# Pre-norm attention plus mixture-of-experts feed-forward with shared and routed experts

A Trainium2 kernel in raw Bass, and a series of changes to it. Each change is traced through the code, then its result is given.

The kernel normalises the tokens, chooses two experts per token in `route_block`, runs shared and routed experts through `feed_forward`, and adds attention in `attention_block`. `feed_forward` works in rounds of U products. PE computes `up`, ACT applies Silu and rounds each product into `p_hi`, DVE forms the product and the remainder `p_lo`, and PE's `down` consumes both 4 products later from rings of 8 slots. In `attention_block` the gpsimd engine gathers the routed rows by index and sums them with the base rows and the attention output. Every engine runs its own queue, `feed_forward` and `attention_block` unroll the first and last rounds around a `Fori`, and counting semaphores order the queues against each other.

## The inputs

The reference program's inputs, by name, type and shape:

~~~text
L0_attn_x: float32 [16, 512, 128]
L0_attn_ln_g: float32 [128]
L0_attn_ln_b: float32 [128]
L0_attn_Wq: float32 [128, 128]
L0_attn_bq: float32 [128]
L0_attn_Wk: float32 [128, 128]
L0_attn_bk: float32 [128]
L0_attn_Wv: float32 [128, 128]
L0_attn_bv: float32 [128]
L0_ffn_router_w: float32 [8, 128]
L0_ffn_expert_bias: float32 [8]
L0_ffn_w1: float32 [8, 256, 128]
L0_ffn_w3: float32 [8, 256, 128]
L0_ffn_w2: float32 [8, 128, 256]
L0_ffn_sw1: float32 [2, 256, 128]
L0_ffn_sw3: float32 [2, 256, 128]
L0_ffn_sw2: float32 [2, 128, 256]
~~~

## The kernel

This version passes the check below. Parts that the changes do not touch are left out, as marked.

~~~python
from contextlib import ExitStack
import concourse.bass as bass
from concourse import mybir
F32 = mybir.dt.float32
F32R = mybir.dt.float32r
U32 = mybir.dt.uint32
ALU = mybir.AluOpType
ACT = mybir.ActivationFunctionType
AX_X = mybir.AxisListType.X
P = 128
EPS = 1e-5
TERMS = 4
GROUP = 4
HI_SLOTS_Q = (0, 1)
LO_SLOT_Q = 2
HI_SLOTS_K = (0, 2)
LO_SLOT_K = 1
SHIFT_SLOT = 3
PROBS_RING = 4
TOP_K = 2
BANKS = 3
FAR_BELOW = -3.0e38
def prenorm_attention_moe(nc, x, vecs, wqkv, experts, router, router_bias, rank, tile_no, tri, ident_in, out):
    B, T, D = x.shape
    E = router.shape[1]
    NE = experts.shape[1]
    HID = experts.shape[2] // 3
    NB = T // P
    TB = B * NB
    HC = HID // P
    HEADS = 16
    DH = D // HEADS
    GROUPS = HEADS // GROUP
    SCALE = float(DH) ** -0.5
    ROWS = DH * TERMS
    G_ALL = B * GROUPS
    TILES = (TOP_K * B * T + E * (T - 1)) // T
    assert D == P and ROWS * GROUP == P and T == 512 and B % 2 == 0 and GROUPS == 4 and NB == 4
    assert tile_no.shape[0] >= TILES >= B
    def scratch(name, shape):
        return nc.dram_tensor(name, shape, F32, kind="Internal").ap()
# ... lines 42 to 45 left out
    with ExitStack() as outer:
        def keep(name, shape, dt):
            return outer.enter_context(nc.sbuf_tensor(name, shape, dt))
# ... lines 49 to 59 left out
def attention_block(nc, env):
    vecs, wqkv, out = (env[k] for k in ("vecs", "wqkv", "out"))
    B, T, D, NB, NE, HID, DH, HEADS, GROUPS, ROWS, G_ALL, SCALE = (
# ... lines 63 to 65 left out
    LAST_PREP = B - 2
    with ExitStack() as ctx:
        def sb(name, shape, dt):
            return ctx.enter_context(nc.sbuf_tensor(name, shape, dt))
        def sem(name):
            return ctx.enter_context(nc.semaphore(name))
# ... lines 72 to 75 left out
        wp_lo = sb("wp_lo", [P, 3, D], F32R)
        xn = sb("xn_tile", [P, 2, NB, D], F32)
        xa = sb("xa", [P, NB, D], F32)
        r2 = sb("r2_tile", [P, NB], F32)
        slot = sb("slot_tile", [P, TOP_K, NB], U32)
        pick = sb("pick_tile", [P, TOP_K, NB], F32)
        routed = sb("routed", [P, TOP_K, NB, D], F32)
        base = sb("base", [P, 2, NB, D], F32)
        total = sb("total", [P, 2, NB, D], F32)
        xaT = sb("xaT", [P, T], F32)
        xaT_hi = sb("xaT_hi", [P, T], F32R)
        xaT_lo = sb("xaT_lo", [P, T], F32R)
        qT = sb("qT", [P, T], F32)
        kT = sb("kT", [P, T], F32)
        vT = sb("vT", [P, T], F32)
        q_terms = sb("q_terms", [P, 2, TERMS, T], F32R)
        k_terms = sb("k_terms", [P, 2, TERMS, T], F32R)
        q_stack = sb("q_stack", [P, GROUPS, GROUP, T], F32R)
        k_stack = sb("k_stack", [P, GROUPS, T], F32R)
        v_one = sb("v_one", [P, 2, NB, HEADS, DH + 1], F32)
        maxima = sb("maxima", [P, 2, GROUP * NB], F32)
        shift = sb("shift", [GROUP * NB, 2, P], F32R)
        probs = sb("probs", [P, PROBS_RING, GROUP, T], F32)
        oT = sb("oT", [P, T], F32)
        recip = sb("recip", [P, NB, GROUP], F32)
        fence = sb("fence", [P, 1], F32)
        attn = sb("attn", [P, 2, NB, D], F32)
        ps_scores = ctx.enter_context(nc.psum_tensor("ps_scores", [P, BANKS, T], F32))
        ps_scoresT = ctx.enter_context(nc.psum_tensor("ps_scoresT", [P, BANKS, T], F32))
        ps_out = ctx.enter_context(nc.psum_tensor("ps_out", [P, T], F32))
        ps_misc = ctx.enter_context(nc.psum_tensor("ps_misc", [P, T], F32))
        params_loaded = sem("params_loaded")
        consts_ready = sem("consts_ready")
        pool_consts = sem("pool_consts")
        xn_loaded = [sem("xn_loaded0"), sem("xn_loaded1")]
        r2_taken = sem("r2_taken")
        xa_ready = sem("xa_ready")
        picked = sem("picked")
        gathered = [sem("gathered0"), sem("gathered1")]
        base_loaded = [sem("base_loaded0"), sem("base_loaded1")]
        total_step = sem("total_step")
        total_stored = [sem("total_stored0"), sem("total_stored1")]
        misc_filled = sem("misc_filled")
        misc_emptied = sem("misc_emptied")
        xa_hi_ready = sem("xa_hi_ready")
        xa_lo_ready = sem("xa_lo_ready")
        hi_terms = sem("hi_terms")
        lo_terms = sem("lo_terms")
        stacks_loaded = [sem(f"stacks_loaded{g}") for g in range(GROUPS)]
        scores_ready = sem("scores_ready")
        maxima_ready = sem("maxima_ready")
# ... lines 127 to 132 left out
        PARAM_DMAS = 2
        TOTAL = TOP_K + 3
        USES = 2 * GROUPS + 5
        block = ctx.enter_context(nc.Block())
        LEAD_USES = 10
        PREP_BEFORE = (0, 1, 2, 4)
        def misc_before(b, g):
            if not isinstance(b, int):
                return b * USES + (LEAD_USES + 2 * g - 1 + PREP_BEFORE[g])
            G = b * GROUPS + g
# ... lines 143 to 150 left out
        def use_m(b, g):
            return misc_before(b, g)
        def use_t(b, g):
            last = isinstance(b, int) and b == B - 1 and g == GROUPS - 1
            return misc_before(b, g) + (0 if last else 1)
        def use_prep(b, g, n):
            first = isinstance(b, int) and b == 0 and g == 0
            return misc_before(b, g) + (1 if first else 2) + n
        def use_of(kind, n):
            lead = {"xa": 0, "q": 1, "k": 2, "v": 3, "vt": 4}[kind]
# ... lines 161 to 168 left out
        def bank(g, par, k):
            ring = 2 * GROUPS * GROUP * NB
            at = (par * GROUPS + g) * GROUP * NB + k
            if at >= BANKS:
                return at % BANKS, BANKS
            last = max(v for v in range(ring) if v % BANKS == at)
            return at, at + ring - last
        def batches(eng, body):
            body(0, 0)
            body(1, 1)
            with eng.Fori(1, B // 2 - 1) as pair:
                body(pair * 2, 0)
                body(pair * 2 + 1, 1)
            body(B - 2, 0)
            body(B - 1, 1)
        def at_start(b, g=0):
            return isinstance(b, int) and b == 0 and g == 0
        def at_end(b, g=3):
            return isinstance(b, int) and b == B - 1 and g == GROUPS - 1
        def prepares(b):
            return not isinstance(b, int) or b < LAST_PREP
        def has_next(b):
            return not isinstance(b, int) or b < B - 1
        def half(b, par):
            return b // 2 if isinstance(b, int) else (b - par) // 2
        @block.sync
        def _(sp):
# ... lines 196 to 230 left out
            load_base(0, 0)
            sp.wait_ge(pool_consts, 2)
            for g in range(GROUPS):
                load_stacks(0, 0, g, None)
            load_shift(0, 0, LEAD_USES)
            def body(b, par):
                for g in range(GROUPS):
                    G = b * GROUPS + g
                    if g == 0 and prepares(b):
                        load_xn(b + 2, par)
                    if not at_end(b, g):
                        load_shift((g + 1) % GROUPS, (g + 1) % 2, use_m(b, g) + 1)
                    if g == 1 and has_next(b):
                        load_base(b + 1, 1 - par)
                    if g == 2 and not (isinstance(b, int) and b == 0):
                        store_total(b - 1, 1 - par)
                    if has_next(b):
                        load_stacks(b + 1, 1 - par, g, (G + 1) * (GROUP * NB))
            batches(sp, body)
            store_total(B - 1, (B - 1) % 2)
            for stored in total_stored:
                sp.wait_ge(stored, 8 * B)
        @block.gpsimd
        def _(pool):
            pool.memset(q_stack[:, :, :, :].bitcast(F32), 0.0).then_inc(pool_consts, 1)
            pool.memset(fence[:, :], 0.0)
            pool.memset(q_terms[:, :, SHIFT_SLOT, :].bitcast(F32), 0.0)
            pool.memset(k_terms[:, :, SHIFT_SLOT, :].bitcast(F32), 1.0).then_inc(pool_consts, 1)
            def wide(v):
                return v.rearrange("p (n o) -> p n o", o=1).broadcast_to([P, NB, D])
            def take_r2(n):
                pool.tensor_copy(r2[:, :], r2_all[:, bass.ds(n * NB, NB)]).then_inc(r2_taken, 1)
            def scale_xn(n, par):
                pool.wait_ge(r2_taken, n + 1)
                if not (isinstance(n, int) and n == 0):
                    pool.wait_ge(misc_filled, use_of("xa", n - 1) + 1)
                pool.wait_ge(xn_loaded[par], (half(n, par) + 1) * 16)
                pool.tensor_tensor(xa[:, :, :], xn[:, par], wide(r2[:, :]), ALU.mult).then_inc(xa_ready, 1)
            def take_picks(n):
                for k in range(TOP_K):
                    pool.tensor_copy(slot[:, k, :], slots[k][:, bass.ds(n * NB, NB)]).then_inc(picked, 1)
                    pool.tensor_copy(pick[:, k, :], picks[k][:, bass.ds(n * NB, NB)]).then_inc(picked, 1)
            def gather(n):
                pool.wait_ge(picked, n * (2 * TOP_K) + 2 * TOP_K)
                pool.tensor_tensor(fence[:, :], fence[:, :], fence[:, :], ALU.mult)
                for k in range(TOP_K):
                    for t in range(NB):
                        pool.indirect_dma_start(routed[:, k, t, :], None, routed_dram,
                                                bass.IndirectOffsetOnAxis(ap=slot[:, k, t:t + 1], axis=0)
                                                ).then_inc(gathered[k], 16)
            def add_up(n, par):
                step = n * TOTAL
                for k in range(TOP_K):
                    pool.wait_ge(gathered[k], n * (16 * NB) + 16 * NB)
                    pool.tensor_tensor(routed[:, k], routed[:, k], wide(pick[:, k, :]), ALU.mult).then_inc(total_step, 1)
                pool.wait_ge(base_loaded[par], (half(n, par) + 1) * 16)
                if not (isinstance(n, int) and n < 2):
                    pool.wait_ge(total_stored[par], half(n, par) * 16)
                pool.wait_ge(total_step, step + TOP_K)
                pool.tensor_tensor(total[:, par], routed[:, 0], routed[:, 1], ALU.add).then_inc(total_step, 1)
                pool.wait_ge(total_step, step + (TOP_K + 1))
                pool.tensor_tensor(total[:, par], total[:, par], base[:, par], ALU.add).then_inc(total_step, 1)
                last = misc_before(B - 1, GROUPS - 1) + 2 if isinstance(n, int) and n == B - 1 else use_t(n + 1, 0) + 1
                pool.wait_ge(misc_emptied, last)
                pool.wait_ge(total_step, step + (TOP_K + 2))
                pool.tensor_tensor(total[:, par], total[:, par], attn[:, par], ALU.add).then_inc(total_step, 1)
            def split_xa(n):
                pool.wait_ge(xa_hi_ready, n + 1)
                if not (isinstance(n, int) and n == 0):
                    pool.wait_ge(misc_filled, use_of("v", n - 1) + 1)
# ... lines 301 to 316 left out
            def body(b, par):
                if not (isinstance(b, int) and b == 0):
                    take_picks(b - 1)
                if prepares(b):
                    take_r2(b + 2)
                if not (isinstance(b, int) and b == 0):
                    gather(b - 1)
                if prepares(b):
                    scale_xn(b + 2, par)
                if not (isinstance(b, int) and b == 0):
                    add_up(b - 1, 1 - par)
                if prepares(b):
                    split_xa(b + 2)
                    split_qk(b + 2, par)
# ... lines 331 to 335 left out
        def _(pe):
# ... lines 337 to 339 left out
            def turn_blocks(use, src):
                begin(use)
                for t in range(NB):
                    last = pe.transpose(ps_misc[:, t * P:(t + 1) * P], src[:, t, :], ident[:, :])
                last.then_inc(misc_filled, 1)
            def prep(kind, n):
                use = use_of(kind, n)
# ... lines 347 to 401 left out
            def body(b, par):
                for g in range(GROUPS):
                    G = b * GROUPS + g
                    ahead = not isinstance(b, int) or G + 2 < G_ALL
                    pe.wait_ge(shift_loaded, G * (16 * GROUP) + 16 * GROUP)
                    if ahead:
                        g2 = (g + 2) % GROUPS
                        pe.wait_ge(stacks_loaded[g2], (b + (1 + (g + 2) // GROUPS)) * 80)
                    for m in range(NB):
                        for k in range(m * GROUP, (m + 1) * GROUP):
                            scoresT(G, g, par, k)
                            if ahead:
                                scores(G + 2, g2, par if g < 2 else 1 - par, k)
                        if m > 0:
                            values(G, g, par, m - 1)
                        elif not at_start(b, g):
                            values(G - 1, (g - 1) % GROUPS, par if g else 1 - par, NB - 1)
                        if m == 0 and not at_end(b, g):
                            turn_maxima(use_m(b, g), G + 1, (g + 1) % 2)
                        if m == 1 and not at_start(b, g):
                            turn_output(use_t(b, g), G - 1)
                        if m == 2 and g == 0 and has_next(b):
                            prep("vt", b + 1)
                        if m >= 2 and g and prepares(b):
                            kind = {(1, 3): "xa", (2, 2): "q", (2, 3): "k", (3, 2): "v"}.get((g, m))
                            if kind:
                                prep(kind, b + 2)
# ... lines 429 to 432 left out
        def _(act):
            act.wait_ge(params_loaded, 16 * PARAM_DMAS)
            act.wait_ge(consts_ready, 3)
            def empty(kind, n):
                use = use_of(kind, n)
                act.wait_ge(misc_filled, use + 1)
                first = isinstance(n, int) and n == 0
                if kind == "xa":
                    if not first:
                        act.wait_ge(xa_lo_ready, n)
                    op = act.activation(xaT[:, :], ps_misc[:, :], ACT.Identity, bias=vec[:, 1:2], scale=vec[:, 0:1])
                elif kind == "q":
                    if not first:
                        act.wait_ge(lo_terms, n * 2 - 1)
                    op = act.activation(qT[:, :], ps_misc[:, :], ACT.Identity, bias=bq_scaled[:, :], scale=SCALE)
                elif kind == "k":
                    if not first:
                        act.wait_ge(lo_terms, n * 2)
                    op = act.activation(kT[:, :], ps_misc[:, :], ACT.Identity, bias=vec[:, 3:4])
# ... lines 452 to 468 left out
            def body(b, par):
                for g in range(GROUPS):
                    G = b * GROUPS + g
                    for k in range(GROUP * NB):
                        m, j = k // GROUP, k % GROUP
                        act.wait_ge(scoresT_ready, G * 16 + (k + 1))
                        if j == 0 and not (isinstance(b, int) and G * NB + m < PROBS_RING):
                            act.wait_ge(pv_done, G * NB + (m + 1 - PROBS_RING))
                        act.activation(probs[:, m, j, :], ps_scoresT[:, bank(g, par, k)[0], :], ACT.Exp).then_inc(probs_ready, 1)
                        if k == 5 and not at_start(b, g):
                            read_output(G - 1)
                        if g == 0 and k == 13 and has_next(b):
                            place_values(b + 1, 1 - par)
                        if prepares(b):
                            kind = {(2, 1): "xa", (2, 9): "q", (3, 1): "k", (3, 13): "v"}.get((g, k))
                            if kind:
                                empty(kind, b + 2)
# ... lines 486 to 488 left out
        def _(dve):
# ... lines 490 to 493 left out
            dve.wait_ge(consts_ready, 2)
            dve.tensor_scalar(bq_scaled[:, :], vec[:, 2:3], SCALE, None, ALU.mult)
            dve.tensor_tensor(wp_lo[:, :, :], wp_raw[:, :, :], wp_hi[:, :, :].bitcast(F32),
                              ALU.subtract).then_inc(consts_ready, 1)
# ... lines 498 to 515 left out
            def make_shift(use, par):
                dve.wait_ge(misc_filled, use + 1)
                dve.tensor_scalar(shift[:, par, :], ps_misc[0:GROUP * NB, 0:P], -1.0, None,
                                  ALU.mult).then_inc(misc_emptied, 1)
            def finish_output(use, G, g, par, b_before=None):
                dve.wait_ge(misc_filled, use + 1)
# ... lines 522 to 529 left out
                rb = recip[:, :, :].rearrange("p n (j o) -> p n j o", o=1).broadcast_to([P, NB, GROUP, DH])
                dve.tensor_tensor(dst, o[:, :, :, 0:DH], rb, ALU.mult).then_inc(misc_emptied, 1)
            for n in range(2):
                round_xa(n)
# ... lines 534 to 539 left out
            def body(b, par):
                for g in range(GROUPS):
                    G = b * GROUPS + g
                    ahead = not isinstance(b, int) or G + 2 < G_ALL
                    for k in range(GROUP * NB):
                        if ahead:
                            take_maxima(G + 2, (g + 2) % GROUPS, par if g < 2 else 1 - par, k)
                        if k == 4 and not at_end(b, g):
                            make_shift(use_m(b, g), (g + 1) % 2)
                        if k == 9 and not at_start(b, g):
                            finish_output(use_t(b, g), G - 1, (g - 1) % GROUPS, par if g else 1 - par, b - 1)
                        if prepares(b):
                            if (g, k) == (2, 2):
                                round_xa(b + 2)
                            if (g, k) == (2, 14):
                                round_terms("q", b + 2, par)
                            if (g, k) == (3, 4):
                                round_terms("k", b + 2, par)
            batches(dve, body)
            finish_output(misc_before(B - 1, GROUPS - 1) + 1, G_ALL - 1, GROUPS - 1, (B - 1) % 2)
def route_block(nc, env):
    x, experts, router, router_bias, rank, tile_no, tri, ident_in = (
        env[k] for k in ("x", "experts", "router", "router_bias", "rank", "tile_no", "tri", "ident_in"))
    B, T, D, NB, TB, E, NE, HID, TILES = (env[k] for k in ("B", "T", "D", "NB", "TB", "E", "NE", "HID", "TILES"))
    weights_dram, slots_dram, ident, xn, r2, picks, slots, tile_expert = (
        env[k] for k in ("weights_dram", "slots_dram", "ident", "xn", "r2", "picks", "slots", "tile_expert"))
    CHUNK = 4
    CHUNKS = B // CHUNK
    CB = CHUNK * NB
    with ExitStack() as ctx:
        def sb(name, shape, dt=F32):
            return ctx.enter_context(nc.sbuf_tensor(name, shape, dt))
        def sem(name):
            return ctx.enter_context(nc.semaphore(name))
# ... lines 574 to 593 left out
        ps_turn = ctx.enter_context(nc.psum_tensor("ps_turn", [P, 2, T], F32))
        ps_logits = ctx.enter_context(nc.psum_tensor("ps_logits", [P, TB, E], F32))
        ps_within = ctx.enter_context(nc.psum_tensor("ps_within", [P, TB, E], F32))
        ps_counts = ctx.enter_context(nc.psum_tensor("ps_counts", [P, TB, E], F32))
# ... lines 598 to 616 left out
        PARAMS = 6
        STEP_DIFF = 12
        STEP_PICKED = 14
        @block.sync
        def _(sp):
            for n in range(B):
                sp.dma_start(xn[:, n * NB:(n + 1) * NB, :],
                             x[n].rearrange("(n p) d -> p n d", p=P)).then_inc(x_loaded[n], 16)
                if n == 1:
                    sp.dma_start(ident[:, :], ident_in).then_inc(params, 16)
                    sp.dma_start(w_router[:, :], router).then_inc(params, 16)
                    sp.dma_start(bias8[:, :], router_bias.partition_broadcast(P)).then_inc(params, 16)
                    sp.dma_start(rank8[:, :], rank.partition_broadcast(P)).then_inc(params, 16)
                    sp.dma_start(numbers[:, :], tile_no[0:TILES].partition_broadcast(P)).then_inc(params, 16)
                    sp.dma_start(before[:, :], tri).then_inc(params, 16)
            for e in range(2):
                sp.dma_start(w_raw[:, e, :], experts[:, e, :]).then_inc(w_raw_loaded[e], 16)
            sp.wait_ge(consts, 2)
            for i in range(TILES):
                sp.dma_start(slots_dram[i * T:(i + 1) * T].rearrange("(p n) d -> p n d", p=P),
                             zeros[:, :, :]).then_inc(zeroed, 16)
            for e in range(NE):
                sp.wait_ge(w_lo_ready, e + 1)
                sp.dma_start(weights_dram[e], w_split[:, e % 2].bitcast(F32)).then_inc(w_stored[e % 2], 16)
                if e + 2 < NE:
                    sp.dma_start(w_raw[:, e % 2, :], experts[:, e + 2, :]).then_inc(w_raw_loaded[e % 2], 16)
            sp.wait_ge(zeroed, 16 * TILES)
            for stored in w_stored:
                sp.wait_ge(stored, 8 * NE)
        @block.gpsimd
        def _(pool):
# ... lines 648 to 652 left out
            def coefficients(c):
# ... lines 654 to 658 left out
                for n, (dst, a, b, op) in enumerate((
                        (ve, var, eps, ALU.add), (r, ve, half_, ALU.pow), (mr, mean, r, ALU.mult),
                        (bias, mr, minus, ALU.mult), (vr, var, r, ALU.mult), (vrr, vr, r, ALU.mult),
                        (ve2, vrr, eps, ALU.add), (r2[:, t], ve2, half_, ALU.pow))):
                    pool.tensor_tensor(dst, a, b, op).then_inc(coef_step, 1)
# ... lines 664 to 673 left out
        def _(pe):
            def logits(n):
                pe.wait_ge(xnT_ready, n + 1)
                for t in range(NB):
                    mm = pe.matmul(ps_logits[:, n * NB + t, :], xnT[:, n % 2, t * P:(t + 1) * P],
                                   w_router[:, :], start=True, stop=True)
                mm.then_inc(logits_done, 1)
            pe.wait_ge(params, 16 * PARAMS)
            for n in range(B):
                pe.wait_ge(normed, (n + 1) * NB)
                if n >= 2:
                    pe.wait_ge(xnT_ready, n - 1)
                for t in range(NB):
                    mm = pe.transpose(ps_turn[:, n % 2, t * P:(t + 1) * P], xn[:, n * NB + t, :], ident[:, :])
                mm.then_inc(turned, 1)
                if n:
                    logits(n - 1)
            logits(B - 1)
            pe.wait_ge(step, STEP_PICKED)
            flat = wide_tiles[10][:, :, :].rearrange("p t e -> p (t e)")
            pe.matmul(ps_within[:, :, :].rearrange("p t e -> p (t e)"), before[:, :], flat, start=True, stop=True)
            pe.matmul(ps_counts[:, :, :].rearrange("p t e -> p (t e)"), ones[:, :], flat,
                      start=True, stop=True).then_inc(counted, 1)
        @block.scalar
        def _(act):
            def round_weights(e):
                act.wait_ge(w_raw_loaded[e % 2], 16 * (e // 2 + 1))
                if e >= 2:
                    act.wait_ge(w_stored[e % 2], 16 * (e // 2))
                act.activation(w_split[:, e % 2, 0, :], w_raw[:, e % 2, :], ACT.Copy).then_inc(w_hi_ready, 1)
            for n in range(B):
                act.wait_ge(turned, n + 1)
                if n >= 2:
                    act.wait_ge(logits_done, n - 1)
                act.activation(xnT[:, n % 2, :], ps_turn[:, n % 2, :], ACT.Copy).then_inc(xnT_ready, 1)
            for e in range(2):
                round_weights(e)
            act.wait_ge(step, STEP_DIFF)
            act.activation(token_tiles[5][:, :], token_tiles[4][:, :], ACT.Exp).then_inc(exp_ready, 1)
            for e in range(2, NE):
                round_weights(e)
        @block.vector
        def _(dve):
# ... lines 717 to 726 left out
            def normalise(n):
                dve.wait_ge(coef_step, n // CHUNK * 8 + 4)
                for t in range(n * NB, (n + 1) * NB):
                    dve.tensor_scalar(xn[:, t, :], xn[:, t, :], coef[:, 1, t:t + 1], coef[:, 3, t:t + 1],
                                      ALU.mult, ALU.add).then_inc(normed, 1)
            for c in range(CHUNKS + 1):
                for n in range(c * CHUNK, (c + 1) * CHUNK):
# ... lines 734 to 739 left out
            def by_token(v):
                return v.rearrange("p (t o) -> p t o", o=1).broadcast_to([P, v.shape[1], E])
# ... lines 742 to 745 left out
            m1, k1, m2, k2, diff, e, total, s1, s2 = (v[:, :] for v in token_tiles)
            count, tiles, tiles_upto, tiles_before, first = (v[:, :] for v in expert_tiles)
            w1, w2 = (v[:, :] for v in picks)
            dve.wait_ge(params, 16 * PARAMS)
# ... lines 750 to 752 left out
            steps = [
                lambda: dve.tensor_tensor(logits, ps_logits[:, :, :], by_expert(bias8[:, :]), ALU.add),
                lambda: dve.tensor_reduce(m1, logits, AX_X, ALU.max),
                lambda: dve.tensor_tensor(eq1, logits, by_token(m1), ALU.is_equal),
                lambda: dve.tensor_tensor(key1, eq1, by_expert(rank8[:, :]), ALU.mult),
                lambda: dve.tensor_reduce(k1, key1, AX_X, ALU.max),
                lambda: dve.tensor_tensor(sel1, key1, by_token(k1), ALU.is_equal),
                lambda: dve.scalar_tensor_tensor(out=rest, in0=sel1, scalar=FAR_BELOW, in1=logits,
                                                 op0=ALU.mult, op1=ALU.add),
                lambda: dve.tensor_reduce(m2, rest, AX_X, ALU.max),
                lambda: dve.tensor_tensor(eq2, rest, by_token(m2), ALU.is_equal),
                lambda: dve.tensor_tensor(key2, eq2, by_expert(rank8[:, :]), ALU.mult),
                lambda: dve.tensor_reduce(k2, key2, AX_X, ALU.max),
                lambda: dve.tensor_tensor(diff, m2, m1, ALU.subtract),
# ... lines 767 to 769 left out
                lambda: dve.reciprocal(w1, total),
                lambda: dve.tensor_tensor(w2, e, w1, ALU.mult),
            ]
            steps += [lambda e_=e_: scan(upto[:, :, e_], one, ps_counts[:, :, e_], 0.0, ALU.mult, ALU.add)
                      for e_ in range(E)]
            steps += [
                lambda: dve.tensor_scalar(count, upto[:, TB - 1, :], 1.0 / T, None, ALU.mult),
                lambda: dve.tensor_tensor(more_than[:, :, :],
                                          count.rearrange("p (e o) -> p e o", o=1).broadcast_to([P, E, B]),
                                          numbers[:, 0:B].rearrange("p (o n) -> p o n", o=1).broadcast_to([P, E, B]),
                                          ALU.is_gt),
                lambda: dve.tensor_reduce(tiles, more_than[:, :, :], AX_X, ALU.add),
                lambda: scan(tiles_upto, ones[:, 0:E], tiles, 0.0, ALU.mult, ALU.add),
                lambda: dve.tensor_tensor(tiles_before, tiles_upto, tiles, ALU.subtract),
                lambda: dve.tensor_scalar(first, tiles_before, float(T), None, ALU.mult),
                lambda: dve.tensor_tensor(earlier, upto, ps_counts[:, :, :], ALU.subtract),
                lambda: dve.tensor_tensor(place, earlier, ps_within[:, :, :], ALU.add),
                lambda: dve.tensor_tensor(place_all, place, by_expert(first), ALU.add),
                lambda: dve.tensor_tensor(slot1, place_all, sel1, ALU.mult),
                lambda: dve.tensor_tensor(slot2, place_all, sel2, ALU.mult),
                lambda: dve.tensor_reduce(s1, slot1, AX_X, ALU.add),
                lambda: dve.tensor_reduce(s2, slot2, AX_X, ALU.add),
# ... lines 792 to 805 left out
def shared_block(nc, env):
    B, E = env["B"], env["E"]
# ... lines 808 to 814 left out
    NB = env["NB"]
    def tokens(n):
        return xn[:, bass.ds(n * NB, NB), :]
    def residual(n):
        src = x[n] if isinstance(n, int) else x[bass.ds(n, 1)].rearrange("o t d -> (o t) d")
        return src.rearrange("(n p) d -> p n d", p=P)
    def result(n):
        return base_dram[n] if isinstance(n, int) else base_dram[bass.ds(n, 1)].rearrange("o p n d -> (o p) n d")
    feed_forward(nc, env, "s", B, 2, tokens, result, residual=residual, meanwhile=scatter)
def routed_block(nc, env):
    slots_dram, routed_dram, T = (env[k] for k in ("slots_dram", "routed_dram", "T"))
    def rows(dram):
        return lambda n: dram[bass.ds(n * T, T)].rearrange("(n p) d -> p n d", p=P)
    feed_forward(nc, env, "t", env["TILES"], 1, rows(slots_dram), rows(routed_dram), by_tile=True)
def feed_forward(nc, env, name, rounds, per_round, tokens, result, residual=None, meanwhile=None, by_tile=False):
    T, D, NB, E, NE, HID, HC, TILES = (env[k] for k in ("T", "D", "NB", "E", "NE", "HID", "HC", "TILES"))
    weights_dram, ident, tile_expert = (env[k] for k in ("weights_dram", "ident", "tile_expert"))
    RING = 8
    U = per_round * HC
    R = RING // U
    LAG = 4
    SPLIT = 2
    D_LAG = LAG // U
    W_RING = 4 if by_tile else 1
    assert LAG % U == 0 and RING % U == 0 and SPLIT <= U and (not by_tile or R == W_RING)
    with ExitStack() as ctx:
        def sb(label, shape, dt):
            return ctx.enter_context(nc.sbuf_tensor(f"{name}_{label}", shape, dt))
        def sem(label):
            return ctx.enter_context(nc.semaphore(f"{name}_{label}"))
        def ps(label, shape):
            return ctx.enter_context(nc.psum_tensor(f"{name}_{label}", shape, F32))
# ... lines 847 to 849 left out
        x_lo = sb("x_lo", [P, 2, T], F32R)
        gate = sb("gate", [P, RING, T], F32)
        prod = sb("prod", [P, RING, T], F32)
        p_hi = sb("p_hi", [P, RING, T], F32R)
        p_lo = sb("p_lo", [P, RING, T], F32R)
        res = sb("res", [P, 2, NB, D], F32)
        yT = sb("yT", [P, T], F32)
        y_out = sb("y_out", [P, 2, NB, D], F32)
        ps_h1 = ps("ps_h1", [P, 2, T])
        ps_h3 = ps("ps_h3", [P, 2, T])
        ps_y = ps("ps_y", [P, 2, T])
        ps_in = ps("ps_in", [P, T])
        ps_out = ps("ps_out", [P, T])
        w_loaded = [sem(f"w_loaded{n}") for n in range(W_RING)]
        xt_loaded = [sem("xt_loaded0"), sem("xt_loaded1")]
        res_loaded = [sem("res_loaded0"), sem("res_loaded1")]
        x_turned = sem("x_turned")
        x_hi_ready = sem("x_hi_ready")
        x_lo_ready = sem("x_lo_ready")
        h1_ready = sem("h1_ready")
        h3_ready = sem("h3_ready")
        gate_ready = sem("gate_ready")
        prod_ready = sem("prod_ready")
        p_hi_ready = sem("p_hi_ready")
        p_lo_ready = sem("p_lo_ready")
        down_done = sem("down_done")
        yT_ready = sem("yT_ready")
        y_turned = sem("y_turned")
        y_ready = sem("y_ready")
        y_stored = [sem("y_stored0"), sem("y_stored1")]
        scattered = sem("scattered")
        block = ctx.enter_context(nc.Block())
        def each_round(eng, body, first=-1):
            last = rounds - R - rounds % R
            for n in range(first, R):
                body(n, n % R)
            with eng.Fori(1, last // R) as turn:
                for q in range(R):
                    body(turn * R + q, q)
            for n in range(last, rounds + D_LAG + 1):
                body(n, n % R)
        def exists(n):
            return not isinstance(n, int) or 0 <= n < rounds
        def later(n, k):
            return not isinstance(n, int) or n >= k
        def times(n, q, ring):
            return n // ring + 1 if isinstance(n, int) else (n - q % ring) // ring + 1
        @block.sync
        def _(sp):
            def load_tokens(n, q):
                if later(n, 2):
                    sp.wait_ge(x_turned, n - 1)
                sp.dma_start(xt[:, q % 2], tokens(n)).then_inc(xt_loaded[q % 2], 16)
            def load_residual(n, q):
                if later(n, 2):
                    sp.wait_ge(y_ready, n - 1)
                sp.dma_start(res[:, q % 2], residual(n)).then_inc(res_loaded[q % 2], 16)
            def load_weights(n, q):
                if later(n, W_RING):
                    sp.wait_ge(down_done, (n - (W_RING - 1)) * U)
                e = sp.value_load(tile_expert[0:1, bass.ds(n, 1)], min_val=0, max_val=E - 1)
                sp.dma_start(w[:, q, 0].bitcast(F32),
                             weights_dram[bass.ds(e, 1)].rearrange("o p k c -> (o p) k c")).then_inc(w_loaded[q], 16)
            if not by_tile:
                for e in range(E, NE):
                    sp.dma_start(w[:, 0, e - E].bitcast(F32), weights_dram[e]).then_inc(w_loaded[0], 16)
            def body(n, q):
                if exists(n + 2):
                    load_tokens(n + 2, (q + 2) % R)
                if by_tile and exists(n + 2):
                    load_weights(n + 2, (q + 2) % R)
                if residual and exists(n - D_LAG):
                    load_residual(n - D_LAG, (q - D_LAG) % R)
                done = n - 1 - D_LAG
                if exists(done):
                    sp.wait_ge(y_ready, done + 1)
                    sp.dma_start(result(done), y_out[:, (q - 1 - D_LAG) % 2]).then_inc(y_stored[(q - 1 - D_LAG) % 2], 16)
            each_round(sp, body, -2)
            for k, stored in enumerate(y_stored):
                sp.wait_ge(stored, 16 * ((rounds + 1 - k) // 2))
        if meanwhile:
            @block.gpsimd
            def _(pool):
                meanwhile(pool, scattered)
        @block.tensor
        def _(pe):
            def turn_in(n, q):
                pe.wait_ge(xt_loaded[q % 2], times(n, q, 2) * 16)
                if later(n, 1):
                    pe.wait_ge(x_lo_ready, n)
                for t in range(NB):
                    mm = pe.transpose(ps_in[:, t * P:(t + 1) * P], xt[:, q % 2, t, :], ident[:, :])
                mm.then_inc(x_turned, 1)
            def turn_out(n):
                pe.wait_ge(yT_ready, n + 1)
                if later(n, 1):
                    pe.wait_ge(y_ready, n)
                for t in range(NB):
                    mm = pe.transpose(ps_out[:, t * P:(t + 1) * P], yT[:, t * P:(t + 1) * P], ident[:, :])
                mm.then_inc(y_turned, 1)
            def up(n, q, u):
                e, hc = u // HC, u % HC
                N = n * U + u
# ... lines 953 to 964 left out
            def down(n, q, u):
# ... lines 966 to 970 left out
                w_hi, w_lo = (w[:, q % W_RING, e, k, cols] for k in range(2))
                bank, r = ps_y[:, q % 2, :], (q * U + u) % RING
                pe.matmul(bank, w_hi, p_hi[:, r, :], start=(u == 0), stop=False)
                pe.matmul(bank, w_hi, p_lo[:, r, :], start=False, stop=False)
                pe.matmul(bank, w_lo, p_hi[:, r, :], start=False, stop=(u == U - 1)).then_inc(down_done, 1)
            def body(n, q):
                if exists(n + 1):
                    turn_in(n + 1, (q + 1) % R)
                for u in range(U):
                    if exists(n):
                        up(n, q, u)
                    if u == U - 1 and exists(n - 1 - D_LAG):
                        turn_out(n - 1 - D_LAG)
                    if exists(n - D_LAG):
                        down(n - D_LAG, (q - D_LAG) % R, u)
            if not by_tile:
                pe.wait_ge(w_loaded[0], 16 * (NE - E))
            each_round(pe, body)
        @block.scalar
        def _(act):
            def round_x(n, q):
                act.wait_ge(x_turned, n + 1)
                if later(n, 2):
                    act.wait_ge(h3_ready, (n - 1) * U)
                act.activation(x_hi[:, q % 2, :], ps_in[:, :], ACT.Copy).then_inc(x_hi_ready, 1)
            def silu(n, q, u):
                N = n * U + u
                act.wait_ge(h1_ready, N + 1)
                if not (isinstance(N, int) and N < RING):
                    act.wait_ge(prod_ready, N - (RING - 1))
                act.activation(gate[:, (q * U + u) % RING, :], ps_h1[:, u % 2, :], ACT.Silu).then_inc(gate_ready, 1)
            def round_product(N, r):
                act.wait_ge(prod_ready, N + 1)
                if not (isinstance(N, int) and N < RING):
                    act.wait_ge(down_done, N - (RING - 2))
                act.activation(p_hi[:, r, :], prod[:, r, :], ACT.Copy).then_inc(p_hi_ready, 1)
            def read_y(n, q):
                act.wait_ge(down_done, n * U + U)
                if later(n, 1):
                    act.wait_ge(y_turned, n)
                act.activation(yT[:, :], ps_y[:, q % 2, :], ACT.Copy).then_inc(yT_ready, 1)
            def body(n, q):
                for u in range(U):
                    if exists(n):
                        silu(n, q, u)
                    if u == 0 and exists(n + 1):
                        round_x(n + 1, (q + 1) % R)
                    if u == 0 and exists(n - 1 - D_LAG):
                        read_y(n - 1 - D_LAG, (q - 1 - D_LAG) % R)
                    N = n * U + (u - SPLIT)
                    if not isinstance(n, int) or 0 <= N < rounds * U:
                        round_product(N, (q * U + u - SPLIT) % RING)
            each_round(act, body)
        @block.vector
        def _(dve):
            def split_x(n, q):
                dve.wait_ge(x_hi_ready, n + 1)
                dve.tensor_tensor(x_lo[:, q % 2, :], ps_in[:, :], x_hi[:, q % 2, :].bitcast(F32),
                                  ALU.subtract).then_inc(x_lo_ready, 1)
            def multiply(n, q, u):
                N = n * U + u
                r = (q * U + u) % RING
                dve.wait_ge(gate_ready, N + 1)
                dve.wait_ge(h3_ready, N + 1)
                if not (isinstance(N, int) and N < RING):
                    dve.wait_ge(p_lo_ready, N - (RING - 1))
                dve.tensor_tensor(prod[:, r, :], ps_h3[:, u % 2, :], gate[:, r, :], ALU.mult).then_inc(prod_ready, 1)
            def split_product(N, r):
                dve.wait_ge(p_hi_ready, N + 1)
                if not (isinstance(N, int) and N < RING):
                    dve.wait_ge(down_done, N - (RING - 2))
                dve.tensor_tensor(p_lo[:, r, :], prod[:, r, :], p_hi[:, r, :].bitcast(F32),
                                  ALU.subtract).then_inc(p_lo_ready, 1)
            def finish(n, q):
                dve.wait_ge(y_turned, n + 1)
                if later(n, 2):
                    dve.wait_ge(y_stored[q % 2], (times(n, q, 2) - 1) * 16)
                src = ps_out[:, :].rearrange("p (n d) -> p n d", d=D)
                if residual:
                    dve.wait_ge(res_loaded[q % 2], times(n, q, 2) * 16)
                    dve.tensor_tensor(y_out[:, q % 2], src, res[:, q % 2], ALU.add).then_inc(y_ready, 1)
                else:
                    dve.tensor_copy(y_out[:, q % 2], src).then_inc(y_ready, 1)
            def body(n, q):
                for u in range(U):
                    if exists(n):
                        multiply(n, q, u)
                    if u == 0 and exists(n + 1):
                        split_x(n + 1, (q + 1) % R)
                    N = n * U + (u - SPLIT)
                    if not isinstance(n, int) or 0 <= N < rounds * U:
                        split_product(N, (q * U + u - SPLIT) % RING)
                    if u == U - 1 and exists(n - 1 - D_LAG):
                        finish(n - 1 - D_LAG, (q - 1 - D_LAG) % R)
            each_round(dve, body)
def kernel(**inputs):
    import numpy as np
    import concourse.bacc as bacc
    from concourse.bass_utils import run_bass_kernel_spmd as run
    a = {k.replace("L0_attn_", "a_").replace("L0_ffn_", "f_"): np.asarray(v) for k, v in inputs.items()}
    x = np.ascontiguousarray(a["a_x"])
    D = x.shape[2]
    def first_layer(w):
        return w.transpose(2, 0, 1)
# ... lines 1075 to 1093 left out
    for name, v in laid.items():
        v = np.ascontiguousarray(v)
        arrays[f"{name}_dram"] = v
        args.append(nc.dram_tensor(f"{name}_dram", v.shape, mybir.dt.from_np(v.dtype), kind="ExternalInput").ap())
    args.append(nc.dram_tensor("out_dram", x.shape, F32, kind="ExternalOutput").ap())
# ... lines 1099 to 1102 left out
~~~

## The check

Each version is built for the chip and then run in the instruction-level simulator with its race detector on. The run must end, and the outputs must be finite and agree with the reference within bounds. A version can fail by a data race (a PSUM bank conflict among them), a semaphore race, a deadlock, NaN or inf, wrong values, a read of memory that it has not written, or a refusal by the build. The simulator fills memory that was never written with NaN and refuses most reads of bytes that still belong to an earlier tile.

## Change 1, to the kernel above

~~~diff
--- before.py
+++ after.py
@@ -881,9 +881,9 @@
         block = ctx.enter_context(nc.Block())
         def each_round(eng, body, first=-1):
             last = rounds - R - rounds % R
-            for n in range(first, R):
+            for n in range(first, 2 * R):
                 body(n, n % R)
-            with eng.Fori(1, last // R) as turn:
+            with eng.Fori(2, last // R) as turn:
                 for q in range(R):
                     body(turn * R + q, q)
             for n in range(last, rounds + D_LAG + 1):
@@ -1002,7 +1002,7 @@
             def round_product(N, r):
                 act.wait_ge(prod_ready, N + 1)
                 if not (isinstance(N, int) and N < RING):
-                    act.wait_ge(down_done, N - (RING - 2))
+                    act.wait_ge(down_done, N - (RING - 1))
                 act.activation(p_hi[:, r, :], prod[:, r, :], ACT.Copy).then_inc(p_hi_ready, 1)
             def read_y(n, q):
                 act.wait_ge(down_done, n * U + U)
@@ -1038,7 +1038,7 @@
             def split_product(N, r):
                 dve.wait_ge(p_hi_ready, N + 1)
                 if not (isinstance(N, int) and N < RING):
-                    dve.wait_ge(down_done, N - (RING - 2))
+                    dve.wait_ge(down_done, N - (RING - 1))
                 dve.tensor_tensor(p_lo[:, r, :], prod[:, r, :], p_hi[:, r, :].bitcast(F32),
                                   ALU.subtract).then_inc(p_lo_ready, 1)
             def finish(n, q):
~~~

The change runs the first 2 * R rounds of each_round unrolled, starts the Fori at 2, and lowers the down_done count awaited in round_product and split_product from N - (RING - 2) to N - (RING - 1). Two things are to be checked: whether each round is issued exactly once on every engine, and whether the down_done wait covers the last matmul reading the p_hi and p_lo slots being overwritten.

With RING = 8, `R == W_RING` makes U = 2, R = 4 in the routed block, so HC = 2, and U = 4, R = 2 in the shared one. Every engine queue of the four goes through `each_round`. `Fori(1, last // R)` opened with turn 1, rounds R to 2 * R - 1. The Python loop now issues those, the `Fori` goes on from turn 2, and the tail starts at `last`. With `last` at least 3 * R, as when the old loop has a turn 2 (shared, four chunks of 4: `last` = 14), each round is issued once.

Product N uses slot N % 8. `down` raises `down_done` once per product, on its third matmul, so product N - 8 gives N - 7, which is `N - (RING - 1)`. The TensorE page of the Trainium skill has matmuls complete in program order, so all three reads of `p_hi` and `p_lo` precede that count. `multiply` for N awaits `p_lo_ready` N - 7, which covers DVE's own read of `p_hi`. Only N < 8 skips the wait, on fresh slots; in the `Fori` N starts at 14.

Verdict: it passes the check.

Result: the version passed the check.

## Change 2, to the kernel above

~~~diff
--- before.py
+++ after.py
@@ -98,7 +98,6 @@
         probs = sb("probs", [P, PROBS_RING, GROUP, T], F32)
         oT = sb("oT", [P, T], F32)
         recip = sb("recip", [P, NB, GROUP], F32)
-        fence = sb("fence", [P, 1], F32)
         attn = sb("attn", [P, 2, NB, D], F32)
         ps_scores = ctx.enter_context(nc.psum_tensor("ps_scores", [P, BANKS, T], F32))
         ps_scoresT = ctx.enter_context(nc.psum_tensor("ps_scoresT", [P, BANKS, T], F32))
@@ -253,7 +252,6 @@
         @block.gpsimd
         def _(pool):
             pool.memset(q_stack[:, :, :, :].bitcast(F32), 0.0).then_inc(pool_consts, 1)
-            pool.memset(fence[:, :], 0.0)
             pool.memset(q_terms[:, :, SHIFT_SLOT, :].bitcast(F32), 0.0)
             pool.memset(k_terms[:, :, SHIFT_SLOT, :].bitcast(F32), 1.0).then_inc(pool_consts, 1)
             def wide(v):
@@ -272,7 +270,6 @@
                     pool.tensor_copy(pick[:, k, :], picks[k][:, bass.ds(n * NB, NB)]).then_inc(picked, 1)
             def gather(n):
                 pool.wait_ge(picked, n * (2 * TOP_K) + 2 * TOP_K)
-                pool.tensor_tensor(fence[:, :], fence[:, :], fence[:, :], ALU.mult)
                 for k in range(TOP_K):
                     for t in range(NB):
                         pool.indirect_dma_start(routed[:, k, t, :], None, routed_dram,
~~~

The change removes the fence tile, its memset, and the tensor_tensor on it that gather issues between its wait on picked and its indirect DMAs. Two things are to be checked: whether the wait on picked ensures that slot is fully written before indirect_dma_start uses it, and whether every read of routed by the previous add_up has finished before the new gather writes there.

`take_picks(n)` issues two copies into `slot` and two into `pick`, each adding 1 to `picked`. `gather(n)` waits for `n * (2 * TOP_K) + 2 * TOP_K`, that is 4n + 4, and `take_picks(n + 1)` stands behind it on the same queue. No later increment can fill the count, so all copies up to batch n have completed. The DMA page of the Trainium skill puts a semaphore wait on the issuing sequencer, before dispatch. The indirect DMAs therefore start with `slot` complete, and no printed line but the removed multiplication itself read `fence`.

In `add_up(n - 1)`, `routed` is read by two multiplications in place and by the sum into `total`. These raise `total_step` to step + 3. `pool.wait_ge(total_step, step + (TOP_K + 1))` awaits exactly 3 above step before `base` is added. `body` calls `add_up` after its own `gather`, so the next `gather` stands behind that wait, with every read of `routed` finished. `slot` is also safe from overwriting: `add_up(n)` awaits 64n + 64 on both `gathered` semaphores before `take_picks(n + 1)`.

Verdict: it passes the check.

Result: the version passed the check.

## Change 3, on top of change 1

~~~diff
--- before.py
+++ after.py
@@ -1002,7 +1002,7 @@
             def round_product(N, r):
                 act.wait_ge(prod_ready, N + 1)
                 if not (isinstance(N, int) and N < RING):
-                    act.wait_ge(down_done, N - (RING - 1))
+                    act.wait_ge(down_done, N - (RING - 2))
                 act.activation(p_hi[:, r, :], prod[:, r, :], ACT.Copy).then_inc(p_hi_ready, 1)
             def read_y(n, q):
                 act.wait_ge(down_done, n * U + U)
~~~

The change raises the down_done count that round_product awaits from N - (RING - 1) to N - (RING - 2), leaving split_product at N - (RING - 1). Two things are to be checked: whether the down call that supplies round_product's count can run without the product being rounded, and whether split_product's own wait covers the last read of the p_lo slot it overwrites.

`round_product` for product N first passes `act.wait_ge(prod_ready, N + 1)`, so `multiply` for N has run, and that waited for `h3_ready` at N + 1, the output of `up` for N. PE's `body` issues `up(n, q, u)` and then `down(n - D_LAG, ...)`, where D_LAG * U = LAG = 4. Between `up` for N - 1 and `up` for N stands `down` for N - 5. Matmuls complete in program order, so `down_done` is at least N - 4 by then. The raised count `N - (RING - 2)` is N - 6, supplied by `down` for N - 7, a product rounded seven calls earlier. It is already there and depends on no rounding of N.

`split_product` overwrites `p_lo` slot N % 8, last filled for product N - 8. The only reader of `p_lo` is the second matmul of `down`, and the third matmul of that call adds the increment. Product N - 8 brings `down_done` to N - 7, which is `N - (RING - 1)`. The awaited increment therefore comes after the last read of the slot. For N below 8 the slot is fresh.

Verdict: it passes the check.

Result: the version passed the check.

## Change 4, on top of change 1

~~~diff
--- before.py
+++ after.py
@@ -1038,7 +1038,7 @@
             def split_product(N, r):
                 dve.wait_ge(p_hi_ready, N + 1)
                 if not (isinstance(N, int) and N < RING):
-                    dve.wait_ge(down_done, N - (RING - 1))
+                    dve.wait_ge(down_done, N - (RING - 2))
                 dve.tensor_tensor(p_lo[:, r, :], prod[:, r, :], p_hi[:, r, :].bitcast(F32),
                                   ALU.subtract).then_inc(p_lo_ready, 1)
             def finish(n, q):
~~~

The change raises the down_done count that split_product awaits from N - (RING - 1) to N - (RING - 2), leaving round_product at N - (RING - 1). Two things are to be checked: whether round_product's wait covers every read of the p_hi slot it overwrites, and whether the down call that supplies split_product's count can finish without any later p_lo_ready increment.

`p_hi` slot N % 8 last held product N - 8. PE reads it in the first and third matmuls of `down`; the third adds 1 to `down_done` and brings it to N - 7. That is `N - (RING - 1)`, the count `round_product` awaits, and matmuls complete in program order, so both reads lie before it. DVE reads the slot in `split_product` for N - 8, which raises `p_lo_ready` to N - 7. `multiply` for N waits for that same `p_lo_ready` count before it raises `prod_ready` to N + 1, which `round_product` awaits first. Every reader is covered.

`split_product` now asks for N - 6, which `down` for N - 7 supplies. That call uses the `p_lo` of N - 7, made seven `split_product` calls earlier on the same DVE queue. Moreover `dve.wait_ge(p_hi_ready, N + 1)` comes first and implies that `multiply` for N has consumed the output of `up` for N. On PE `down` for N - 5 precedes that `up`, since LAG is 4. `down_done` is then at least N - 4, so the wait needs no later `p_lo_ready` increment.

Verdict: it passes the check.

Result: the version passed the check.
